# A change to a kernel

A Trainium2 kernel in raw Bass. Each change is traced through the code before it is run; then its result is given, and at the end why.

## The inputs

The reference program's inputs, by name, type and shape:

~~~text
x: float32 [64, 64, 128]
ctx_1024: float32 [64, 64, 128]
L0_attn_w_qkv: float32 [384, 128]
L0_attn_w_out: float32 [128, 128]
L0_xattn_q_w: float32 [128, 128]
L0_xattn_q_b: float32 [128]
L0_xattn_k_w: float32 [128, 128]
L0_xattn_k_b: float32 [128]
L0_xattn_v_w: float32 [128, 128]
L0_xattn_v_b: float32 [128]
L0_xattn_o_w: float32 [128, 128]
L0_xattn_o_b: float32 [128]
L0_ffn_router_w: float32 [128, 8]
L0_ffn_w1: float32 [8, 128, 128]
L0_ffn_w2: float32 [8, 128, 128]
L0_ffn_shared_gate_up: float32 [128, 256]
L0_ffn_shared_down: float32 [128, 128]
L0_ffn_shared_gate_w: float32 [128, 1]
~~~

## The kernel

This version passes the check below. Parts that the changes do not touch are left out, as marked.

~~~python
from contextlib import ExitStack
import numpy as np
import concourse.bass as bass
from concourse import mybir
ALU = mybir.AluOpType
ACT = mybir.ActivationFunctionType
F32 = mybir.dt.float32
F16 = mybir.dt.float16
U32 = mybir.dt.uint32
AX_X = mybir.AxisListType.X
P = 128
D = 128
H, DH, S = 16, 8, 64
TOKENS = 64 * S
TILES = 4
G = TILES * P
NG = TOKENS // G
E = 8
PAIRS = H // 2
V_PAIR = 64
BANKS = 8
RING = 3
EPS = 1e-5
SCALE = float(DH) ** -0.5
W_SCALE = 256.0
MASK_ROOT = 32768.0
INV_SCALE = 64.0
W_QA, W_KA, W_VA, W_QB, W_QBR, W_KB, W_KBR, W_VB = range(8)
W_1 = 8
W_UP = W_1 + E + 1
W_2 = W_UP + 1
SHARED = E - 1
W_OA = W_2 + E + 1
W_OB = W_OA + 4
NW = W_OB + 4
NW16 = W_UP + 1
ROUTER = 16
HEADS_IN = {"A": 4, "B": 2}
FIRST = {"A": 0, "B": S}
MAX_ROW = {"A": 96, "B": 112}
STACK = {"A": 16 + 16 * 4, "B": 16 + 16 * 2}
ZERO_FILLS = {"A": 5, "B": 4}
CLEARED = 5
BY_SCALAR = (1, 2)
def turn_at(u):
    needed_now = u[0] == "B" or unit(SLOT[u] + 3) == ("B", u[1])
    return 1 if needed_now else 3
LEAD = 3
UNITS = [("A", n) for n in range(LEAD)]
for n_ in range(NG):
    UNITS.append(("B", n_))
    if n_ + LEAD < NG:
        UNITS.append(("A", n_ + LEAD))
NU = len(UNITS)
SLOT = {u: i for i, u in enumerate(UNITS)}
FIRST_SLOT, LAST_SLOT = -2, NU + 2
def unit(s):
    return UNITS[s] if 0 <= s < NU else None
def values_at(i):
    if not unit(i):
        return None
    same = i > 0 and UNITS[i - 1][0] == UNITS[i][0]
    return i - 1 if same else i - 2
def experts_at(s):
    first = unit(s - 1)
    second = unit(s - 2)
    return (first[1] if first and first[0] == "B" else None,
            second[1] if second and second[0] == "B" else None)
def normed_at(s):
    return experts_at(s - 1)[1]
def decoder_layer(nc, x, x_t, ctx_t, weights, router, row_consts, v_biases, biases, c_ident, c_masks,
                  c_den_ones, c_spread, out):
    ctx = ExitStack()
    with ctx:
        def sb(name, shape, dt=F32):
            return ctx.enter_context(nc.sbuf_tensor(name, shape, dt))
        def sem(name):
            return ctx.enter_context(nc.semaphore(name))
        w2 = sb("w2", [P, E + 1, D])
        wo = sb("wo", [P, 8, D])
        w16 = sb("w16", [P, 2, NW16, D], F16)
        rw = sb("rw", [P, E + 1])
        rw16 = sb("rw16", [P, 2, E + 1], F16)
        rows3 = sb("rows3", [P, 2, D])
        v_bias = sb("v_bias", [P, 2, P])
        out_bias = v_bias[:, 0:1, :]
        bias = sb("bias", [P, 4])
        bias_s = sb("bias_s", [P, 4])
        ident = sb("ident", [P, P])
        ident16 = sb("ident16", [P, P], F16)
        masks = sb("masks", [S, 3, S], F16)
        den_ones = sb("den_ones", [P, 8, 32])
        spread = sb("spread", [P, TILES, P], F16)
        half_neg = sb("half_neg", [P, TILES])
        eps = sb("eps", [P, TILES])
        veps = sb("veps", [P, TILES])
        warm = sb("warm", [P, 4])
        seg = sb("seg", [P, TILES, E])
        xt, ct = sb("xt", [P, G]), sb("ct", [P, G])
        xn = sb("xn", [P, TILES, D])
        xt16, ct16 = sb("xt16", [P, 2, G], F16), sb("ct16", [P, 2, G], F16)
        split = {n: sb("split_" + n, [P, 2, G], F16) for n in ("qA", "kA", "qB", "kB")}
        q_rows = {a: sb("q_rows" + a, [P, H // r, G], F16) for a, r in HEADS_IN.items()}
        k_rows = {a: sb("k_rows" + a, [P, H // r, G], F16) for a, r in HEADS_IN.items()}
        q_block = {a: sb("q_block" + a, [P, r, H // r, G], F16) for a, r in HEADS_IN.items()}
        k_block = {a: sb("k_block" + a, [P, r, H // r, G], F16) for a, r in HEADS_IN.items()}
        v_block = {a: sb("v_block" + a, [P, TILES * PAIRS, V_PAIR]) for a in "AB"}
        neg_max = {a: sb("neg_max" + a, [P, TILES, H], F16) for a in "AB"}
        neg_max_t = {a: sb("neg_max_t" + a, [H, G], F16) for a in "AB"}
        probs = sb("probs", [P, RING, H * S])
        ctx_raw = sb("ctx_raw", [P, G])
        inv_den = sb("inv_den", [P, 2, S])
        inv_hi, inv_lo = sb("inv_hi", [P, 2, S], F16), sb("inv_lo", [P, 2, S], F16)
        ctx_s = sb("ctx_s", [P, TILES, 2, S])
        roped = sb("roped", [P, 2, G])
        rope_sum = sb("rope_sum", [P, G])
        res = {a: sb("res" + a, [P, TILES, D]) for a in "AB"}
        stats = sb("stats", [P, TILES, 6])
        norms = "ABC"
        mean_var = {j: sb("mean_var" + j, [P, TILES, 2]) for j in norms}
        rstd = {j: sb("rstd" + j, [P, TILES]) for j in norms}
        x1b = sb("x1b", [P, 3, TILES, D])
        x1t16 = sb("x1t16", [P, 2, 2, G], F16)
        x2 = sb("x2", [P, 2, TILES, D])
        x2t16 = sb("x2t16", [P, 2, 2, G], F16)
        turned16 = {"A": x1t16, "B": x2t16}
        def in16(a, n):
            if a == "A" and n in (1, 2):
                return x2t16[:, n - 1]
            if (a, n) == ("B", NG - 2):
                return xt16[:]
            return (xt16 if a == "A" else ct16)[:]
        logit = sb("logit", [P, TILES, E + 1])
        top = sb("top", [P, TILES, 8])
        small = [sb(f"small{k}", [P, TILES, E]) for k in range(5)]
        col = [sb(f"col{k}", [P, TILES]) for k in range(4)]
        gate = sb("gate", [P, 2, TILES, E + 1])
        act_h = sb("act_h", [P, 4, G])
        moe = sb("moe", [P, 2, TILES, D])
        raw_b = roped[:].rearrange("p s t -> p (s t)")[:, 0:W_1 * D].rearrange("p (w d) -> p w d", d=D)
        raw_1 = act_h[:].rearrange("p s t -> p (s t)")[:, 0:(NW16 - W_1) * D].rearrange("p (w d) -> p w d", d=D)
        bank = [ctx.enter_context(nc.psum_tensor(f"bank{i}", [P, 512], F32)) for i in range(BANKS)]
        scratch = {p + a: [nc.dram_tensor(f"scratch_{p}{a}{k}", [3, P, G], F16).ap() for k in range(2)]
                   for p in "qk" for a in "AB"}
        vector_banks, scalar_banks = (bank[0], bank[1], bank[6]), (bank[2], bank[3])
        ctx_bank, y_bank, side_bank = bank[4], bank[5], bank[7]
        place = {}
        def per_attention(name):
            return {a: sem(name + a) for a in "AB"}
        loaded, pool_const = sem("weights_loaded"), sem("pool_const")
        first_in, wo_in, experts_in = sem("first_in"), sem("wo_in"), sem("experts_in")
        zeroed, cleared = per_attention("zeroed"), sem("cleared")
        warm_written, ident_ready = sem("warm_written"), sem("ident_ready")
        w_hi_ready, w_split = sem("w_hi_ready"), sem("w_split")
        bias_scaled, v_bias_projected, out_bias_ready = (sem("bias_scaled"), sem("v_bias_projected"),
                                                         sem("out_bias_ready"))
        in_hi, in_split, in_loaded = per_attention("in_hi"), per_attention("in_split"), per_attention("in_loaded")
        xn_in, stored = sem("xn_in"), sem("stored")
        q_written, k_written = per_attention("q_written"), per_attention("k_written")
        v_written, v_placed = per_attention("v_written"), per_attention("v_placed")
        hi_ready, split_ready = per_attention("hi_ready"), per_attention("split_ready")
        spilled = {p + a: sem("spilled_" + p + a) for p in "qk" for a in "AB"}
        scores_stacked, t_stacked = per_attention("scores_stacked"), per_attention("t_stacked")
        roped_ready, rope_sum_ready = sem("roped_ready"), sem("rope_sum_ready")
        scores_written, max_ready = per_attention("scores_written"), per_attention("max_ready")
        max_turned, max_t_ready = per_attention("max_turned"), per_attention("max_t_ready")
        max_stacked = per_attention("max_stacked")
        t_written, probs_ready = per_attention("t_written"), per_attention("probs_ready")
        probs_used = per_attention("probs_used")
        ctx_written, ctx_kept = per_attention("ctx_written"), per_attention("ctx_kept")
        inv_step, inv_ready = per_attention("inv_step"), per_attention("inv_ready")
        spread_written, ctx_s_ready = per_attention("spread_written"), per_attention("ctx_s_ready")
        y_written, x_turned, x_hi, xt_ready = (per_attention("y_written"), per_attention("x_turned"),
                                               per_attention("x_hi"), per_attention("xt_ready"))
        res_ready = per_attention("res_ready")
        stats_ready, var_ready, rstd_ready, normed = ({j: sem(name + j) for j in norms}
                                                      for name in ("stats_ready", "var_ready", "rstd_ready",
                                                                   "normed"))
        centred = {j: sem("centred" + j) for j in norms}
        veps_ready = {j: sem("veps_ready" + j) for j in norms}
        biased = sem("biased")
        logits_written, logit_ready, exp_ready = sem("logits_written"), sem("logit_ready"), sem("exp_ready")
        router_step = sem("router_step")
        h_written, silu_ready = sem("h_written"), sem("silu_ready")
        up_written, sh_ready = sem("up_written"), sem("sh_ready")
        expert_written, expert_added = sem("expert_written"), sem("expert_added")
        block = ctx.enter_context(nc.Block())
        @block.sync
        def _(sp):
            def load_input(a, n):
                if n > 0:
                    sp.wait_ge(in_split[a], n)
                sp.dma_start((xt if a == "A" else ct)[:], (x_t if a == "A" else ctx_t)[n])\
                  .then_inc(in_loaded[a], 16)
            def spill(a, n, part):
                count = 2 * n + (1 if (part == "q") == (a == "A") else 2)
                step, low = (1, 2) if part == "q" else (2, 1)
                slots = scratch[part + a][n % 2].rearrange("s p t -> p s t")
                sp.wait_ge(hi_ready[a], count)
                sp.dma_start(slots[:, 0:step + 1:step], split[part + a][:, 0:1].to_broadcast([P, 2, G]))\
                  .then_inc(spilled[part + a], 16)
                sp.wait_ge(split_ready[a], count)
                sp.dma_start(slots[:, low], split[part + a][:, 1]).then_inc(spilled[part + a], 16)
            def stack_rows(a, n, part):
                rows, done = (q_rows, scores_stacked) if part == "q" else (k_rows, t_stacked)
                n_r, first = HEADS_IN[a], FIRST[a]
                src = scratch[part + a][n % 2].rearrange("s (e g) t -> (s e) g t", g=H // n_r)
                sp.dma_start(rows[a][first:first + 3 * DH * n_r], src).then_inc(done[a], 16)
            def stack_blocks(a, n, part):
                blocks, done = (q_block, t_stacked) if part == "q" else (k_block, scores_stacked)
                n_r, first = HEADS_IN[a], FIRST[a]
                src = scratch[part + a][n % 2].rearrange("s (d r g) t -> r (s d) g t", r=n_r, d=DH)
                for r in range(n_r):
                    sp.dma_start(blocks[a][first + r:first + 3 * DH * n_r:n_r, r], src[r]).then_inc(done[a], 16)
            def stack_for_scores(a, n, part):
                if n > 0:
                    sp.wait_ge(scores_written[a], 8 * n)
                sp.wait_ge(spilled[part + a], 32 * n + 32)
                if part == "q":
                    stack_rows(a, n, "q")
                else:
                    stack_blocks(a, n, "k")
            def stack_for_t(a, n, part):
                if n > 0:
                    sp.wait_ge(t_written[a], 8 * n)
                sp.wait_ge(spilled[part + a], 32 * n + 32)
                if part == "q":
                    stack_blocks(a, n, "q")
                else:
                    stack_rows(a, n, "k")
            def free_scratch(a, n):
                if n > 1:
                    sp.wait_ge(scores_stacked[a], STACK[a] * (n - 1))
                    sp.wait_ge(t_stacked[a], STACK[a] * (n - 1))
            def maxima(a, n):
                sp.wait_ge(max_t_ready[a], n + 1)
                if n > 0:
                    sp.wait_ge(t_written[a], 8 * n)
                row = q_block[a][MAX_ROW[a]:MAX_ROW[a] + 1].rearrange("p r g t -> p (r g) t")
                sp.dma_start(row, neg_max_t[a][:]).then_inc(max_stacked[a], 16)
# ... lines 241 to 285 left out
            load_input("A", 0)
            sp.dma_start(raw_b[:, 0:W_QB], weights[:, 0:W_QB]).then_inc(first_in, 16)
            sp.dma_start(ident[:], c_ident).then_inc(first_in, 16)
            sp.dma_start(masks[:], c_masks).then_inc(loaded, 16)
            sp.dma_start(raw_b[:, W_QB:W_1], weights[:, W_QB:W_1]).then_inc(loaded, 16)
            sp.dma_start(bias[:], biases).then_inc(loaded, 16)
            for dst, src in ((rows3, row_consts), (v_bias, v_biases), (den_ones, c_den_ones), (spread, c_spread)):
# ... lines 293 to 303 left out
            sp.wait_ge(in_loaded["A"], 16 * NG)
            sp.wait_ge(stored, 16 * NG)
        @block.gpsimd
        def _(pool):
            def input_lo(a, n):
                pool.wait_ge(in_hi[a], n + 1)
                source, dst = xt if a == "A" else ct, in16(a, n)
                pool.tensor_tensor(dst[:, 1, :], source[:], dst[:, 0, :], ALU.subtract).then_inc(in_split[a], 1)
            def rope_sum_and_lo(n, part, k):
                pool.wait_ge(roped_ready, 4 * n + 2 * k)
                if n > 0 or k > 1:
                    pool.wait_ge(split_ready["B"], 2 * n + k - 1)
                pool.tensor_tensor(rope_sum[:], roped[:, 0, :], roped[:, 1, :], ALU.add)\
                    .then_inc(rope_sum_ready, 1)
                pool.wait_ge(rope_sum_ready, 2 * n + k)
                pool.wait_ge(hi_ready["B"], 2 * n + k)
                pool.tensor_tensor(split[part + "B"][:, 1, :], rope_sum[:], split[part + "B"][:, 0, :],
                                   ALU.subtract).then_inc(split_ready["B"], 1)
            def norm_rows(n, j, source, dst):
                pool.wait_ge(var_ready[j], 4 * n + 4)
                pool.tensor_tensor(veps[:], mean_var[j][:, :, 1], eps[:], ALU.add).then_inc(veps_ready[j], 1)
                pool.wait_ge(veps_ready[j], n + 1)
                pool.tensor_tensor(rstd[j][:], veps[:], half_neg[:], ALU.pow).then_inc(rstd_ready[j], 1)
                pool.tensor_tensor(source, source, mean_var[j][:, :, 0:1].to_broadcast([P, TILES, D]),
                                   ALU.subtract).then_inc(centred[j], 1)
                pool.wait_ge(rstd_ready[j], n + 1)
                pool.wait_ge(centred[j], n + 1)
                pool.tensor_tensor(dst, source, rstd[j][:].unsqueeze(2).to_broadcast([P, TILES, D]),
                                   ALU.mult).then_inc(normed[j], 1)
            def add_out_bias(n):
                if n == 0:
                    pool.wait_ge(out_bias_ready, 1)
                pool.wait_ge(normed["A"], n + 1)
                if n >= 3:
                    pool.wait_ge(res_ready["B"], n - 2)
                pool.tensor_tensor(x1b[:, n % 3], res["A"][:], out_bias.to_broadcast([P, TILES, D]),
                                   ALU.add).then_inc(biased, 1)
            def slot(s):
                u, v, w, after = unit(s), unit(s + 1), unit(s + 2), unit(s + 3)
                before = unit(s - 1)
                done = normed_at(s)
                if w and w[0] == "B":
                    rope_sum_and_lo(w[1], "k", 1)
                if after:
                    input_lo(*after)
                if before and before[0] == "A":
                    add_out_bias(before[1])
                if w and w[0] == "B":
                    rope_sum_and_lo(w[1], "q", 2)
                if done is not None:
                    norm_rows(done, "C", moe[:, done % 2], moe[:, done % 2])
                if u and u[0] == "A":
                    n = u[1]
                    norm_rows(n, "A", res["A"][:], res["A"][:])
                if u and u[0] == "B":
                    n = u[1]
                    if n >= 2:
                        pool.wait_ge(expert_added, (E + 1) * (n - 2) + 1)
                        pool.wait_ge(x_turned["B"], n - 1)
                    norm_rows(n, "B", res["B"][:], x2[:, n % 2])
            def clear(buf, done):
                pool.memset(buf.bitcast(U32), 0).then_inc(done, 1)
            clear(k_block["A"][:], zeroed["A"])
            pool.memset(v_block["A"][:], 0.0).then_inc(zeroed["A"], 1)
            clear(q_block["A"][:], zeroed["A"])
            pool.memset(half_neg[:], -0.5).then_inc(pool_const, 1)
            pool.memset(eps[:], EPS).then_inc(pool_const, 1)
            pool.memset(seg[:], 1.0).then_inc(pool_const, 1)
            pool.wait_ge(pool_const, 3)
            pool.memset(seg[:, :, 0:1], 0.0).then_inc(pool_const, 1)
            slot(-2)
            clear(q_block["B"][:], cleared)
            slot(-1)
            pool.wait_ge(in_split["A"], 3)
            clear(k_block["B"][S:P], cleared)
            pool.wait_ge(cleared, 2)
            clear(q_rows["B"][96:128], cleared)
            pool.wait_ge(cleared, 3)
            pool.memset(k_rows["B"][96:128], 1.0).then_inc(cleared, 1)
            pool.wait_ge(cleared, 4)
            pool.memset(v_block["B"][:], 0.0).then_inc(cleared, 1)
            for s in range(0, LAST_SLOT + 1):
                slot(s)
        @block.tensor
        def _(pe):
            free_when = {}
            turn_of = {"vector": 0, "scalar": 0}
            def claim(where, emptied, value):
                if where.name in free_when:
                    semaphore, count = free_when[where.name]
                    pe.wait_ge(semaphore, count)
                free_when[where.name] = (emptied, value)
                return where
            def next_bank(ring, what, emptied, value):
                banks = vector_banks if ring == "vector" else scalar_banks
                place[what] = claim(banks[turn_of[ring] % len(banks)], emptied, value)
                turn_of[ring] += 1
                return place[what]
            def three_products(dst, weights16, slot, moving16):
                pe.matmul(dst, weights16[:, 0, slot, :], moving16[:, 0, :], start=True, stop=False)
                pe.matmul(dst, weights16[:, 0, slot, :], moving16[:, 1, :], start=False, stop=False)
                return pe.matmul(dst, weights16[:, 1, slot, :], moving16[:, 0, :], start=False, stop=True)
            def project_rows(dst, source16, moving16):
                width = moving16[0].shape[-1]
                for t in range(TILES):
                    tokens = slice(t * P, (t + 1) * P)
                    to = dst[:, t * width:(t + 1) * width]
                    pe.matmul(to, source16[:, 0, tokens], moving16[0], start=True, stop=False)
                    pe.matmul(to, source16[:, 0, tokens], moving16[1], start=False, stop=False)
                    mm = pe.matmul(to, source16[:, 1, tokens], moving16[0], start=False, stop=True)
                return mm
            def project_first(n, part):
                pe.wait_ge(in_split["A"], n + 1)
                weight, done, k = (W_QA, q_written, 1) if part == "q" else (W_KA, k_written, 2)
                if part == "q":
                    to = place[part, n] = claim(side_bank, split_ready["A"], 2 * n + k)
                else:
                    to = next_bank("vector", (part, n), split_ready["A"], 2 * n + k)
                three_products(to[:, :], w16, weight, in16("A", n)).then_inc(done["A"], 1)
            def project_roped(n, part, s):
                if part == "k":
                    pe.wait_ge(in_split["B"], n + 1)
                    weight, source, done, k = (W_KB, W_KBR)[s], in16("B", n), k_written, 0
                else:
                    pe.wait_ge(xt_ready["A"], n + 1)
                    weight, source, done, k = (W_QB, W_QBR)[s], x1t16[:, n % 2], q_written, 2
                to = next_bank("vector", ("roped", n, part, s), roped_ready, 4 * n + k + s + 1)
                three_products(to[:, :], w16, weight, source).then_inc(done["B"], 1)
            def project_part(w, k):
                a, n = w
                if a == "A":
                    project_first(n, "qk"[k])
                else:
                    project_roped(n, "kq"[k], 0)
                    project_roped(n, "kq"[k], 1)
            def project_v(a, n):
                pe.wait_ge(in_split[a], n + 1)
                weight = W_VA if a == "A" else W_VB
                to = claim(side_bank, v_placed[a], 2 * n + 2)
                project_rows(to, in16(a, n), (w16[:, 0, weight, :], w16[:, 1, weight, :])).then_inc(v_written[a], 1)
            def turn(a, n):
                pe.wait_ge(normed[a], n + 1)
                to = claim(side_bank, xt_ready[a], n + 1)
                source = res["A"] if a == "A" else x2[:, n % 2]
                for t in range(TILES):
                    mm = pe.transpose(to[:, t * P:(t + 1) * P], source[:, t, :], ident[:])
                mm.then_inc(x_turned[a], 1)
            def half_scores(dst, t, half, a, rows, blocks):
                n_g, width = H // HEADS_IN[a] // 2, HEADS_IN[a] * S
                for gg in range(n_g):
                    g = n_g * half + gg
                    for b in range(2):
                        lo = t * P + 64 * b
                        mm = pe.matmul(dst[64 * b:64 * b + 64, gg * width:gg * width + width],
                                       rows[a][:, g, lo:lo + 64], blocks[a][:, :, g, lo:lo + 64],
                                       start=True, stop=True, skip_group_check=True)
                return mm
            def scores(a, n, t):
                if t == 0:
                    pe.wait_ge(scores_stacked[a], STACK[a] * (n + 1))
                    if n == 0:
                        pe.wait_ge(zeroed[a], ZERO_FILLS[a])
                        if a == "B":
                            pe.wait_ge(cleared, CLEARED)
                for half in range(2):
                    to = next_bank("vector", ("scores", a, n, t, half), max_ready[a], 8 * n + 2 * t + half + 1)
                    half_scores(to, t, half, a, q_rows, k_block).then_inc(scores_written[a], 1)
            def turn_maxima(a, n):
                pe.wait_ge(max_ready[a], 8 * n + 8)
                if a == "A" and n == 0:
                    pe.wait_ge(ident_ready, 1)
                to = claim(side_bank, max_t_ready[a], n + 1)
                for t in range(TILES):
                    mm = pe.matmul(to[0:H, t * P:(t + 1) * P], neg_max[a][:, t, :], ident16[:],
                                   start=True, stop=True)
                mm.then_inc(max_turned[a], 1)
            def t_scores(a, n, t):
                if t == 0:
                    pe.wait_ge(t_stacked[a], STACK[a] * (n + 1))
                    pe.wait_ge(max_stacked[a], 16 * (n + 1))
                for half in range(2):
                    to = next_bank("scalar", ("t", a, n, t, half), probs_ready[a], 8 * n + 2 * t + half + 1)
                    half_scores(to, t, half, a, k_rows, q_block).then_inc(t_written[a], 1)
            def context(a, n, t):
                at_t = (TILES * SLOT[a, n] + t) % RING
                if t == 0:
                    pe.wait_ge(v_placed[a], 2 * n + 2)
                    claim(ctx_bank, ctx_kept[a], n + 1)
                    claim(y_bank, res_ready[a], n + 1)
                for i in range(2):
                    pe.wait_ge(probs_ready[a], 8 * n + 2 * t + i + 1)
                    at = (2 * t + i) * S
                    for x in range(2):
                        for c in range(4):
                            p = 4 * i + c
                            mo = pe.matmul(ctx_bank[32 * c:32 * c + 32, at:at + S],
                                           v_block[a][:, PAIRS * t + p, 24 * x:24 * x + 32],
                                           probs[:, at_t, p * P + x * S:p * P + x * S + S],
                                           start=(x == 0), stop=(x == 1), skip_group_check=True)
                    if t == TILES - 1 and i == 1:
                        mo.then_inc(ctx_written[a], 1)
                heads = probs[:, at_t, :].rearrange("p (i c x q) -> p c x i q", i=2, x=2, q=S)
                for x in range(2):
                    for c in range(4):
                        md = pe.matmul(y_bank[32 * c:32 * c + 32, 0:2 * S], den_ones[:, 2 * t + x, :],
                                       heads[:, c, x], start=(t == 0 and x == 0),
                                       stop=(t == TILES - 1 and x == 1), skip_group_check=True)
                md.then_inc(probs_used[a], 1)
            def spread_sums(a, n):
                pe.wait_ge(inv_ready[a], 2 * n + 2)
                for t in range(TILES):
                    for part in (inv_hi, inv_lo):
                        mm = pe.matmul(y_bank[:, t * P:(t + 1) * P], spread[:, t, :], part[:],
                                       start=(part is inv_hi), stop=(part is inv_lo))
                mm.then_inc(spread_written[a], 1)
            def out_project(a, n):
                pe.wait_ge(ctx_s_ready[a], n + 1)
                if (a, n) == UNITS[0]:
                    pe.wait_ge(wo_in, 16)
                first = 0 if a == "A" else 4
                for t in range(TILES):
                    for i in range(2):
                        for b in range(2):
                            mm = pe.matmul(y_bank[64 * b:64 * b + 64, t * P:(t + 1) * P],
                                           ctx_s[:, t, i, :], wo[:, first + 2 * i + b, :],
                                           start=(i == 0), stop=(i == 1), skip_group_check=True)
                mm.then_inc(y_written[a], 1)
            def logits(n):
                pe.wait_ge(xt_ready["B"], n + 1)
                if n == 0:
                    pe.wait_ge(w_split, 4)
                to = next_bank("vector", ("logits", n), router_step, ROUTER * n + 1)
                project_rows(to, x2t16[:, n % 2], (rw16[:, 0, :], rw16[:, 1, :])).then_inc(logits_written, 1)
            def hidden(n, e):
                if e == 0:
                    pe.wait_ge(xt_ready["B"], n + 1)
                to = next_bank("scalar", ("h", n, e), silu_ready, (E + 1) * n + e + 1)
                three_products(to[:, :], w16, W_1 + e, x2t16[:, n % 2]).then_inc(h_written, 1)
            def up(n):
                to = next_bank("scalar", ("up", n), sh_ready, n + 1)
                three_products(to[:, :], w16, W_UP, x2t16[:, n % 2]).then_inc(up_written, 1)
            def expert(n, e):
                if n == 0 and e == 0:
                    pe.wait_ge(experts_in, 48)
                if e == SHARED:
                    pe.wait_ge(sh_ready, n + 1)
                else:
                    pe.wait_ge(silu_ready, (E + 1) * n + e + 1)
                to = next_bank("vector", ("expert", n, e), expert_added, (E + 1) * n + e + 1)
                source = act_h[:, ((E + 1) * n + e) % 4, :]
                for t in range(TILES):
                    mm = pe.matmul(to[:, t * P:(t + 1) * P], source[:, t * P:(t + 1) * P],
                                   w2[:, e, :], start=True, stop=True)
                mm.then_inc(expert_written, 1)
            def project_out_bias():
                pe.wait_ge(loaded, 16 * 7)
                to = next_bank("vector", "out_bias", out_bias_ready, 1)
                for i in range(2):
                    mm = pe.matmul(to[:, 0:D], v_bias[:, i, :], wo[:, 4 + 2 * i, :], start=(i == 0), stop=(i == 1))
                mm.then_inc(v_bias_projected, 1)
            def experts(s, piece):
                first, second = experts_at(s)
                if second is not None:
                    k = second
                    if piece == 0:
                        hidden(k, 4)
                        hidden(k, 5)
                    if piece == 1:
                        expert(k, 4)
                    if piece == 2:
                        hidden(k, 6)
                        expert(k, 5)
                    if piece == 3:
                        hidden(k, 7)
                        up(k)
                        expert(k, 6)
                    if piece == 4:
                        hidden(k, 8)
                        expert(k, 7)
                        expert(k, 8)
                if first is not None and (second is None or piece == 4):
                    k = first
                    if piece == 0 or second is not None:
                        hidden(k, 0)
                        hidden(k, 1)
                    if piece == 1 or second is not None:
                        expert(k, 0)
                    if piece == 2 or second is not None:
                        hidden(k, 2)
                        expert(k, 1)
                    if piece == 3 or second is not None:
                        hidden(k, 3)
                        expert(k, 2)
                    if piece == 4:
                        expert(k, 3)
            def slot(s):
                u, v, w = unit(s), unit(s + 1), unit(s + 2)
                before = unit(s - 1)
                if w:
                    project_part(w, 0)
                for t in range(TILES):
                    if u:
                        t_scores(*u, t)
                        if t == 2:
                            context(*u, 0)
                            context(*u, 1)
                    if t == 3 and before and before[0] == "B":
                        logits(before[1])
                    if v:
                        scores(*v, t)
                    if w and w[0] == "A" and t == 0:
                        project_part(w, 1)
                    if before and t == turn_at(before):
                        turn(*before)
                    if w and w[0] == "B" and t == 2:
                        project_part(w, 1)
                if u:
                    context(*u, 2)
                    context(*u, 3)
                if v:
                    turn_maxima(*v)
                experts(s, 0)
                if u:
                    spread_sums(*u)
                for i in (s + 1, s + 2):
                    if values_at(i) == s:
                        project_v(*unit(i))
                experts(s, 1)
                experts(s, 2)
                if u:
                    out_project(*u)
                if s == 0:
                    project_out_bias()
                experts(s, 3)
                experts(s, 4)
            pe.wait_ge(first_in, 32)
            pe.wait_ge(w_split, 1)
            slot(-2)
            slot(-1)
            slot(0)
            pe.wait_ge(w_split, 2)
            for s in range(1, LAST_SLOT + 1):
                slot(s)
        @block.scalar
        def _(act):
            def input_hi(a, n):
                act.wait_ge(in_loaded[a], 16 * n + 16)
                if (a, n) == ("A", 3):
                    act.wait_ge(v_written["A"], 1)
                elif (a, n) == ("B", NG - 2):
                    act.wait_ge(v_written["A"], NG)
                elif (a, n) == ("B", NG - 1):
                    act.wait_ge(v_written["B"], NG - 2)
                elif n > 0 and not (a == "A" and n < 3):
                    act.wait_ge(v_written[a], n)
                act.copy(in16(a, n)[:, 0, :], (xt if a == "A" else ct)[:]).then_inc(in_hi[a], 1)
            def hi_part(n, part):
                act.wait_ge((q_written if part == "q" else k_written)["A"], n + 1)
                if n > 0:
                    act.wait_ge(spilled[part + "A"], 32 * n)
                act.activation(split[part + "A"][:, 0, :], place[part, n][:, :], ACT.Copy, scale=1 / W_SCALE)\
                   .then_inc(hi_ready["A"], 1)
            def roped_hi(n, part, k):
                act.wait_ge(rope_sum_ready, 2 * n + k)
                if n > 0:
                    act.wait_ge(spilled[part + "B"], 32 * n)
                act.copy(split[part + "B"][:, 0, :], rope_sum[:]).then_inc(hi_ready["B"], 1)
            def place_v(a, n):
                act.wait_ge(v_written[a], n + 1)
                if n == 0:
                    act.wait_ge(zeroed[a], ZERO_FILLS[a])
                    if a == "B":
                        act.wait_ge(cleared, CLEARED)
                else:
                    act.wait_ge(probs_used[a], 4 * n)
                for b in range(2):
                    rows = v_block[a][64 * b:64 * b + 64].rearrange("p c (x w) -> p c x w", x=2)
                    act.activation(rows[:, :, :, 16 * b:16 * b + DH],
                                   side_bank[64 * b:64 * b + 64, :].rearrange("p (c x d) -> p c x d",
                                                                              x=2, d=DH),
                                   ACT.Copy, scale=1 / W_SCALE).then_inc(v_placed[a], 1)
            def maxima(a, n):
                act.wait_ge(max_turned[a], n + 1)
                if n > 0:
                    act.wait_ge(max_stacked[a], 16 * n)
                act.copy(neg_max_t[a][:], side_bank[0:H, :]).then_inc(max_t_ready[a], 1)
            def send_key_blocks(a, n):
                act.wait_ge(scores_written[a], 8 * n)
                act.wait_ge(spilled["k" + a], 32 * n + 32)
                src = scratch["k" + a][n % 2].rearrange("s (d r g) t -> r (s d) g t", r=HEADS_IN[a], d=DH)
                for r in range(HEADS_IN[a]):
                    rows = slice(FIRST[a] + r, FIRST[a] + 3 * DH * HEADS_IN[a], HEADS_IN[a])
                    act.dma_start(k_block[a][rows, r], src[r]).then_inc(scores_stacked[a], 16)
            def send_maxima(a, n):
                act.wait_ge(max_t_ready[a], n + 1)
                act.wait_ge(t_written[a], 8 * n)
                row = q_block[a][MAX_ROW[a]:MAX_ROW[a] + 1].rearrange("p r g t -> p (r g) t")
                act.dma_start(row, neg_max_t[a][:]).then_inc(max_stacked[a], 16)
            def exps(s, t):
                a, n = unit(s)
                if t >= RING:
                    act.wait_ge(probs_used[a], 4 * n + t - RING + 1)
                elif s > 0:
                    b, m = unit(s - 1)
                    act.wait_ge(probs_used[b], 4 * m + TILES + t - RING + 1)
                for half in range(2):
                    act.wait_ge(t_written[a], 8 * n + 2 * t + half + 1)
                    act.activation(probs[:, (TILES * s + t) % RING, half * 512:half * 512 + 512],
                                   place["t", a, n, t, half][:, :], ACT.Exp, scale=SCALE)\
                       .then_inc(probs_ready[a], 1)
            def keep_context(s):
                a, n = unit(s)
                act.wait_ge(ctx_written[a], n + 1)
                if s > 0:
                    b, m = unit(s - 1)
                    act.wait_ge(ctx_s_ready[b], m + 1)
                act.copy(ctx_raw[:], ctx_bank[:, :]).then_inc(ctx_kept[a], 1)
            def load_table(function, at):
                act.activation(warm[:, at:at + 1], half_neg[:, 0:1], function).then_inc(warm_written, 1)
            def silu(n, e):
                index = (E + 1) * n + e
                act.wait_ge(h_written, index + 1)
                if index >= 4:
                    act.wait_ge(expert_written, index - 3)
                act.activation(act_h[:, index % 4, :], place["h", n, e][:, :], ACT.Silu,
                               scale=1 / W_SCALE).then_inc(silu_ready, 1)
            def turned_hi(a, n):
                act.wait_ge(x_turned[a], n + 1)
                if a == "B" and n < 2:
                    act.wait_ge(v_written["A"], n + 2)
                if a == "A" and n >= 2:
                    act.wait_ge(q_written["B"], 2 * n - 2)
                if a == "B" and n >= 2:
                    act.wait_ge(h_written, (E + 1) * (n - 1))
                    act.wait_ge(up_written, n - 1)
                act.copy(turned16[a][:, n % 2, 0, :], side_bank[:, :]).then_inc(x_hi[a], 1)
            def router_exps(n):
                act.wait_ge(logit_ready, n + 1)
                act.activation(small[0][:], small[1][:], ACT.Exp).then_inc(exp_ready, 1)
                act.activation(col[0][:].unsqueeze(2), logit[:, :, E:E + 1], ACT.Exp, scale=-1.0)\
                   .then_inc(exp_ready, 1)
            def silus(s, piece):
                first, second = experts_at(s)
                if second is not None:
                    if piece == 0:
                        silu(second, 4)
                        silu(second, 5)
                    if piece == 2:
                        silu(second, 6)
# ... lines 753 to 805 left out
            def weight_hi(raw, first, last):
                act.activation(w16[:, 0, first:last, :], raw, ACT.Copy, scale=W_SCALE).then_inc(w_hi_ready, 1)
            act.wait_ge(first_in, 32)
            weight_hi(raw_b[:, W_QA:W_QB], W_QA, W_QB)
            input_hi("A", 0)
            slot(-2)
            act.wait_ge(loaded, 16 * 7)
            weight_hi(raw_b[:, W_QB:W_1], W_QB, W_1)
            slot(-1)
            slot(0)
# ... lines 816 to 822 left out
        def _(dve):
            def lo_part(n, part, k):
                dve.wait_ge(hi_ready["A"], 2 * n + k)
                buf = split[part + "A"]
                dve.scalar_tensor_tensor(out=buf[:, 1, :], in0=place[part, n][:, :], scalar=1 / W_SCALE,
                                         in1=buf[:, 0, :], op0=ALU.mult, op1=ALU.subtract)\
                   .then_inc(split_ready["A"], 1)
# ... lines 830 to 844 left out
            def low_part(w, k):
                a, n = w
                if a == "A":
                    lo_part(n, "qk"[k], k + 1)
                else:
                    rotate(n, "kq"[k], 0)
                    rotate(n, "kq"[k], 1)
            def maxima(a, n, t):
                for half in range(2):
                    dve.wait_ge(scores_written[a], 8 * n + 2 * t + half + 1)
                    n_r = HEADS_IN[a]
                    n_g = H // n_r // 2
                    dve.tensor_reduce(
                        neg_max[a][:, t, :].rearrange("p (r g) -> p g r", r=n_r)[:, n_g * half:n_g * half + n_g, :],
                        place["scores", a, n, t, half][:, :].rearrange("p (g r k) -> p g r k", g=n_g, k=S),
                        AX_X, ALU.max, negate=True).then_inc(max_ready[a], 1)
            def inverse_sums(a, n):
                dve.wait_ge(probs_used[a], 4 * n + 4)
                dve.reciprocal(inv_den[:].rearrange("p i q -> p (i q)"), y_bank[:, 0:2 * S]).then_inc(inv_step[a], 1)
                dve.wait_ge(inv_step[a], n + 1)
                dve.tensor_copy(inv_hi[:], inv_den[:]).then_inc(inv_ready[a], 1)
                dve.wait_ge(inv_ready[a], 2 * n + 1)
                dve.tensor_tensor(inv_lo[:], inv_den[:], inv_hi[:], ALU.subtract).then_inc(inv_ready[a], 1)
            def normalise(a, n):
                dve.wait_ge(ctx_kept[a], n + 1)
                dve.wait_ge(spread_written[a], n + 1)
                dve.tensor_tensor(ctx_s[:].rearrange("p t i q -> p (t i q)"), y_bank[:, :], ctx_raw[:],
                                  ALU.mult).then_inc(ctx_s_ready[a], 1)
            def statistics(n, j, source):
                if n > 0:
                    dve.wait_ge(normed[j], n)
                for t in range(TILES):
                    dve.bn_stats(stats[:, t, :], source[:, t, :]).then_inc(stats_ready[j], 1)
                dve.wait_ge(stats_ready[j], 4 * n + 4)
                for t in range(TILES):
                    dve.bn_aggr(mean_var[j][:, t, :], stats[:, t, :]).then_inc(var_ready[j], 1)
            def add_residual(a, n):
# ... lines 882 to 888 left out
                else:
# ... lines 890 to 892 left out
                    residual = x1b[:, n % 3]
                dve.tensor_tensor(res[a][:].rearrange("p t d -> p (t d)"), y_bank[:, :],
                                  residual.rearrange("p t d -> p (t d)"), ALU.add).then_inc(res_ready[a], 1)
                dve.wait_ge(res_ready[a], n + 1)
                statistics(n, a, res[a])
            def turned_lo(a, n):
                dve.wait_ge(x_hi[a], n + 1)
                to = turned16[a][:, n % 2]
                dve.tensor_tensor(to[:, 1, :], side_bank[:, :], to[:, 0, :], ALU.subtract).then_inc(xt_ready[a], 1)
            def bc(a):
                return a.to_broadcast([P, TILES, E])
            done = [0]
            def chain(n, ins):
                done[0] += 1
                ins.then_inc(router_step, 1)
                dve.wait_ge(router_step, ROUTER * n + done[0])
            def router_logits(n):
                done[0] = 0
                dve.wait_ge(logits_written, n + 1)
                chain(n, dve.tensor_scalar(logit[:].rearrange("p t e -> p (t e)"),
                                           place["logits", n][:, 0:TILES * (E + 1)], 1 / W_SCALE, None, ALU.mult))
                for t in range(TILES):
                    last = dve.max(top[:, t, :], logit[:, t, 0:E])
                chain(n, last)
                lg, first = logit[:, :, 0:E], top[:, :, 0:1]
                dve.tensor_tensor(small[1][:], lg, bc(first), ALU.subtract).then_inc(logit_ready, 1)
# ... lines 919 to 939 left out
            def shared_hidden(n):
                index = (E + 1) * n + SHARED
                dve.wait_ge(silu_ready, index + 1)
                dve.wait_ge(up_written, n + 1)
                buf = act_h[:, index % 4, :]
                dve.scalar_tensor_tensor(out=buf, in0=place["up", n][:, :], scalar=1 / W_SCALE,
                                         in1=buf, op0=ALU.mult, op1=ALU.mult).then_inc(sh_ready, 1)
# ... lines 947 to 1018 left out
            def weight_lo(raw, first, last):
                dve.scalar_tensor_tensor(out=w16[:, 1, first:last, :], in0=raw, scalar=W_SCALE,
                                         in1=w16[:, 0, first:last, :], op0=ALU.mult, op1=ALU.subtract)\
                   .then_inc(w_split, 1)
            def place_masks(rows, kind):
                dve.tensor_copy(rows, masks[:, kind:kind + 1, :].to_broadcast([S, rows.shape[1], S]))\
                   .then_inc(zeroed["B"], 1)
            def sum_out_bias():
                dve.wait_ge(v_bias_projected, 1)
                dve.tensor_tensor(out_bias[:, 0, :], place["out_bias"][:, 0:D], rows3[:, 0, :], ALU.add)\
                   .then_inc(out_bias_ready, 1)
            dve.memset(q_rows["A"][96:128], 0.0).then_inc(zeroed["A"], 1)
            dve.memset(k_rows["A"][96:128], 1.0).then_inc(zeroed["A"], 1)
            dve.wait_ge(w_hi_ready, 1)
            weight_lo(raw_b[:, W_QA:W_QB], W_QA, W_QB)
            dve.wait_ge(in_hi["A"], 1)
            dve.tensor_tensor(xt16[:, 1, :], xt[:], xt16[:, 0, :], ALU.subtract).then_inc(in_split["A"], 1)
# ... lines 1036 to 1042 left out
            dve.wait_ge(w_hi_ready, 2)
            weight_lo(raw_b[:, W_QB:W_1], W_QB, W_1)
            place_masks(q_rows["B"][0:S].rearrange("p c (b s) -> p (c b) s", s=S), 0)
            place_masks(k_block["B"][0:S].rearrange("p c x (b s) -> p (c x b) s", s=S), 1)
# ... lines 1047 to 1058 left out
def constants():
# ... lines 1060 to 1063 left out
    rope = np.concatenate([np.tile(np.concatenate([cos, cos]), (H, 1)),
                           np.tile(np.concatenate([-sin, sin]), (H, 1))], axis=1)
# ... lines 1066 to 1079 left out
def kernel(**inputs):
# ... lines 1081 to 1085 left out
    def swap_halves(m):
        return m.reshape(H, 2, DH // 2, -1)[:, ::-1].reshape(D, -1)
    def out_slices(m):
        rows = m.T.reshape(2, 4, 2, DH, D)
        slots = np.zeros((2, 2, 4, 2, 2, DH, D), m.dtype)
        for b in range(2):
            slots[:, b, :, b] = rows
        return slots.reshape(4, P, D)
    def by_place(m, n_r):
        return m.reshape(H // n_r, n_r, DH, -1).transpose(2, 1, 0, 3).reshape(D, -1)
# ... lines 1096 to 1119 left out
    aps = {k: nc.dram_tensor("in_" + k, v.shape, mybir.dt.from_np(v.dtype), kind="ExternalInput").ap()
           for k, v in arrays.items()}
    out = nc.dram_tensor("out", (NG, P, TILES, D), F32, kind="ExternalOutput").ap()
# ... lines 1123 to 1127 left out
~~~

## The check

Each version is built for the chip and then run in the instruction-level simulator with its race detector on. The run must end, and the outputs must be finite and agree with the reference within bounds. A version can fail by a data race, a semaphore race, a deadlock, NaN or inf, wrong values, a read of memory that it has not written, or a refusal by the build. The simulator fills memory that was never written with NaN and refuses most reads of bytes that still belong to an earlier tile. The race detector takes semaphore waits and drains, with what follows from them, as order. Queue order serves between TensorE's matmuls and transposes, except in the row-tile case below; on another engine it does not order a compute instruction's write after an earlier compute instruction's read, whatever the distance. It also counts as data races, when nothing orders them, two engines on one PSUM bank and 32-partition quadrant, reads included; two matmuls from different row tiles of one tiling mode into one bank and quadrant; and two Pool instructions in which different Q7 cores both read or both write the same 16 partitions, the cores being counted from each operand's start partition. A wait on an engine's compute instruction covers its earlier compute instructions. Most reads of SBUF or PSUM bytes last written under another tensor's name are refused, padding included.

## Change 1, to the kernel above

~~~diff
--- before.py
+++ after.py
@@ -45,6 +45,7 @@
 def turn_at(u):
     needed_now = u[0] == "B" or unit(SLOT[u] + 3) == ("B", u[1])
     return 1 if needed_now else 3
+IDLE = (14, 11, 9)
 LEAD = 3
 UNITS = [("A", n) for n in range(LEAD)]
 for n_ in range(NG):
@@ -441,6 +442,10 @@
                 weight = W_VA if a == "A" else W_VB
                 to = claim(side_bank, v_placed[a], 2 * n + 2)
                 project_rows(to, in16(a, n), (w16[:, 0, weight, :], w16[:, 1, weight, :])).then_inc(v_written[a], 1)
+            def idle_products(count):
+                for k in range(count):
+                    pe.matmul(y_bank[:, 0:3 * D], w16[:, 0, W_QA, :],
+                              w16[:, 0, W_QA:W_QB].rearrange("p w d -> p (w d)"), start=True, stop=True)
             def turn(a, n):
                 pe.wait_ge(normed[a], n + 1)
                 to = claim(side_bank, xt_ready[a], n + 1)
@@ -602,13 +607,19 @@
                 if w:
                     project_part(w, 0)
                 for t in range(TILES):
+                    if s == 0 and t == 0:
+                        idle_products(IDLE[1])
                     if u:
                         t_scores(*u, t)
+                    if s == 0 and t == 0:
+                        idle_products(IDLE[2])
                         if t == 2:
                             context(*u, 0)
                             context(*u, 1)
                     if t == 3 and before and before[0] == "B":
                         logits(before[1])
+                    if s == -1 and t == 0:
+                        idle_products(IDLE[0])
                     if v:
                         scores(*v, t)
                     if w and w[0] == "A" and t == 0:
~~~

### Trace

1. Hunks in order.
 - Hunk 1 adds `IDLE = (14, 11, 9)`, plain counts.
 - Hunk 2 adds `idle_products`. It writes `y_bank[:, 0:3 * D]` (bank 5, 384 fp32 columns), reads `w16[:, 0, 0:3, :]`, and touches no semaphore.
 - Hunk 3 edits the tensor `slot`. It places 11 products before `t_scores` at s = 0, t = 0, and 9 after it. It places 14 at s = -1, t = 0. The lines `if t == 2:` / `context(*u, 0)` / `context(*u, 1)` now sit under a different `if`.

2. Are the new operands legal? The stationary operand is [128, 128] fp16. The moving operand is `W_QA:W_QB` = 0:3, so 3 × 128 = 384 columns. The output is 384 × 4 = 1536 bytes of a 2 KiB bank. This stays inside the Trainium skill's PSUM rule of one bank and 512 fp32 columns per matmul.

3. Are the weights written before the first idle product? The tensor queue opens with `pe.wait_ge(first_in, 32)` and `pe.wait_ge(w_split, 1)`. The first `weight_lo` gives that increment after `dve.wait_ge(w_hi_ready, 1)`, and `weight_hi(raw_b[:, W_QA:W_QB], W_QA, W_QB)` on ScalarE writes part 0 of those three slots. The read is ordered by that chain.

4. Does any engine touch bank 5 beside the idle products? The printed users are `context`, `spread_sums` and `out_project` on the tensor queue, and `inverse_sums`, `normalise` and `add_residual` on VectorE. The printed VectorE reads wait for `probs_used`, `spread_written` and so on. The first such increment comes from `context` in slot 0, after all 34 products. All idle products use the full array, so no second row tile appears in them. No conflict arises there.

5. Where does `if t == 2:` belong now? Before, it stood inside `if u:` after `t_scores(*u, t)`. After, `if s == 0 and t == 0:` stands at the level of `if u:`, and the next deeper lines are `idle_products(IDLE[2])` and `if t == 2:`. The test t == 2 is therefore reached only with t = 0 and is always false. `context(*u, 0)` and `context(*u, 1)` are issued in no slot: first, middle or last.

6. What left with them?
 - `pe.wait_ge(v_placed[a], 2 * n + 2)` and both claims, of `ctx_bank` and `y_bank`, which stand under `if t == 0`.
 - Two `probs_used` increments per unit.
 - The writes to `ctx_bank` columns 0 to 255, since `at = (2 * t + i) * S`.
 - The `start=True` of the denominator group.

7. Is `v_block` still ordered for unit A0? `values_at(0)` = -2, so `project_v("A", 0)` claims the side bank in slot -2 with `v_placed["A"]` 2 as its release. The later `turn_maxima` in slot -1 claims the same bank and waits for 2. That closes the read for the first unit.

8. Slot 0 by hand, A0, s = 0. `t_scores` t = 0..3 alternate banks 2 and 3. The last two wait for `probs_ready` 5 and 6. `exps(0, 0..2)` need no `probs_used`, so these arrive. `context(A0, 2)` waits for 5 and 6, runs, and `probs_used["A"]` becomes 1. `exps(0, 3)` waits for 4·0 + 3 - 3 + 1 = 1 and runs. `context(A0, 3)` waits for 7 and 8, increments `ctx_written`, and `probs_used["A"]` becomes 2. No further `context` exists for A0.

9. Can the slot go on? `turn_maxima` for A1 comes next. Then `spread_sums` waits for `inv_ready["A"]` ≥ 2. The printed increments of it are in `inverse_sums`, behind `dve.wait_ge(probs_used[a], 4 * n + 4)` = 4. The count stands at 2, and the next `context` lies behind the blocked tensor queue, in slot 1. TensorE waits for VectorE, which waits for TensorE. No schedule breaks this.

10. Other consequences. `keep_context(0)` copies all of `ctx_bank[:, :]` once `ctx_written` is 1, and columns 0 to 255 of bank 4 were never written. This would read unwritten, NaN-filled values. Whether ScalarE reaches it before it stalls depends on its `slot`, which is left out. The denominator sum in `y_bank` also begins with `start=False` on columns 0 to 127, so by the Trainium skill's PSUM page it adds onto the last idle product where the bits are set. That is wrong but finite, and `inverse_sums` never reads it.

11. Weighing. The idle products themselves look sound. The re-nesting drops half of every unit's context work, and slot 0 cannot leave `spread_sums`, since 2 of the 4 needed increments exist. That hang is certain on the printed lines. The unwritten read of bank 4 may show earlier but rests on an unseen order. The forecast is a deadlock in slot 0.

Verdict before the run: it deadlocks (chance of passing: 2 in 100).

### Result

The version read memory that it had not written, or went out of bounds.

~~~text
RuntimeError: Attempt to read data for psum tensor bank4 (id: 5) accessed memory that's partially uninitialized
~~~

## Trying a fix

Step 10 found this fault: the message's bank4 is `ctx_bank`, and the partially uninitialized part is its columns 0 to 255. Step 5 named the line, `if t == 2:` under the wrong `if`. The repair must issue both contexts again, under `if u:` after `t_scores(*u, t)`.

~~~diff
--- before.py
+++ after.py
@@ -612,9 +612,9 @@
                     if u:
                         t_scores(*u, t)
-                    if s == 0 and t == 0:
-                        idle_products(IDLE[2])
                         if t == 2:
                             context(*u, 0)
                             context(*u, 1)
+                    if s == 0 and t == 0:
+                        idle_products(IDLE[2])
                     if t == 3 and before and before[0] == "B":
                         logits(before[1])
~~~

All four contexts per unit return, so bank 4 is fully written and `probs_used` reaches 4 before `spread_sums`. All 34 idle products stay ahead of the first context in the tensor queue, and its `start=True` matmuls clear the bits they leave in `y_bank`. They read only slots 0 to 2 of `w16`, split before the queue opens. The small risk is a bank 5 user in a left-out line. Chance of passing: 95 in 100.

The patched version passed the check.

The run confirms that the nesting was the whole fault: with both calls back under `if u:`, all four contexts run. The pass also shows no conflict on bank 5, which the forecast left open for left-out lines. The patch cures the fault and gives up nothing: all 34 idle products stay. The patched version was not run on a chip.

## Why change 1 failed

A copy out of PSUM needs every column that it reads to have been written, and a wait on a compute instruction shows that it and its engine's earlier compute instructions are done, not that every column was written. `ctx_written` is raised by `context(*u, 3)` alone and stands for all 512 columns only through queue order behind the other three calls. Before the change, `if t == 2:` under `if u:` kept the first two of them, which write columns 0 to 255, ahead of it.

A chip would be harmed (not run): the Trainium skill's PSUM page says data persists from earlier kernels in a process and reads as 0.0 in a fresh one, so the copy would take stale or zero columns, and by the code's counts `spread_sums` would then wait for ever.

The trace in hindsight. Step 11 went wrong, in ranking. Step 10 had the exact fault, but step 11 put the hang first because ScalarE's `slot` is unseen.

It assumed that a certain hang outranks a read on another engine. Yet at s = 0 the only wait in `keep_context` that applies is `ctx_written`, which step 8 shows arriving before `spread_sums` blocks. A blocked TensorE does not stop ScalarE, and a hang appears only once every engine has stopped, so the copy could be met first, and the message shows that it was.

Step 9's counts hold: `probs_used["A"]` stops at 2 and `inverse_sums` needs 4. The patched version lacks that second fault, since four `context` calls give four increments.

Step 7 named the wrong claim. The next claim of `side_bank` after `project_v("A", 0)` is `project_first` with part "q" for A1, which opens slot -1, ahead of `turn_maxima`. Its conclusion stands.

To carry over. When an inserted `if` captures following lines by indentation, list what the captured calls wrote and incremented. Where both an unwritten read and a hang follow, check whether the reader's own waits, and those ahead of it in its queue, are met before counting the hang as first.
